# A change to a kernel

A Trainium2 kernel in raw Bass. Each change is traced through the code before it is run; then its result is given, and at the end why.

## The inputs

From the reference program:

~~~python
kernel_name = 'mk_sandwich_d1_jaxref_r8_8ca1ba'
_drawn_inputs = setup_inputs
def setup_inputs(seed: int=0):
    np.random.seed(seed)
    _w = jnp.asarray
    def _L0_attn_setup():
        import jax, jax.numpy as jnp
        import numpy as np
        key = jax.random.key(seed)
        k1, k2, k3, k4 = jax.random.split(key, 4)
        B, S, D_in, D_state, D_out = (8, 256, 128, 128, 128)
        x = jax.random.normal(k1, (B, S, D_in), dtype=jnp.float32)
        A = jax.random.uniform(k2, (D_state,), dtype=jnp.float32) * 0.1
        B_w = jax.random.uniform(k3, (D_state, D_in), dtype=jnp.float32, minval=-0.01, maxval=0.01)
        bound = 1.0 / np.sqrt(D_state)
        kw, kb = jax.random.split(k4)
        Wo = jax.random.uniform(kw, (D_out, D_state), dtype=jnp.float32, minval=-bound, maxval=bound)
        bo = jax.random.uniform(kb, (D_out,), dtype=jnp.float32, minval=-bound, maxval=bound)
        return {'x': x, 'A': A, 'B_w': B_w, 'Wo': Wo, 'bo': bo}
    _L0_attn_in = _L0_attn_setup()
    def _L0_ffn_setup():
        import jax, jax.numpy as jnp
        import numpy as np
        B, S, H = (2, 256, 128)
        E, I, K = (8, 512, 2)
        def _moe_forward(x, gate_w, wg, wu, wd):
            b, s, h = x.shape
            x_flat = x.reshape(-1, h)
            logits = x_flat @ gate_w.T
            top_v, top_i = jax.lax.top_k(logits, K)
            probs = jax.nn.softmax(top_v.astype(jnp.float32), axis=-1).astype(logits.dtype)
            one_hot = jax.nn.one_hot(top_i, E, dtype=probs.dtype)
            combine = jnp.einsum('tk,tke->et', probs, one_hot)
            def body(acc, ws):
                wge, wue, wde, we = ws
                hidden = jax.nn.silu(x_flat @ wge.T) * (x_flat @ wue.T)
                return (acc + we[:, None] * (hidden @ wde.T), None)
            out, _ = jax.lax.scan(body, jnp.zeros_like(x_flat), (wg, wu, wd, combine))
            return out.reshape(b, s, h)
        key = jax.random.key(seed)
        ks = jax.random.split(key, 5)
        scale_h = 1.0 / np.sqrt(H)
        scale_i = 1.0 / np.sqrt(I)
        x = jax.random.normal(ks[0], (B, S, H), dtype=jnp.float32)
        gate_w = jax.random.normal(ks[1], (E, H), dtype=jnp.float32) * scale_h
        wg = jax.random.normal(ks[2], (E, I, H), dtype=jnp.float32) * scale_h
        wu = jax.random.normal(ks[3], (E, I, H), dtype=jnp.float32) * scale_h
        wd = jax.random.normal(ks[4], (E, H, I), dtype=jnp.float32) * scale_i
        return {'x': x, 'gate_w': gate_w, 'wg': wg, 'wu': wu, 'wd': wd}
    _L0_ffn_in = _L0_ffn_setup()
    _d = {'L0_attn_x': _L0_attn_in['x'], 'L0_attn_A': _L0_attn_in['A'], 'L0_attn_B_w': _L0_attn_in['B_w'], 'L0_attn_Wo': _L0_attn_in['Wo'], 'L0_attn_bo': _L0_attn_in['bo'], 'L0_ffn_gate_w': _L0_ffn_in['gate_w'], 'L0_ffn_wg': _L0_ffn_in['wg'], 'L0_ffn_wu': _L0_ffn_in['wu'], 'L0_ffn_wd': _L0_ffn_in['wd']}
    _x0 = _d['L0_attn_x']
    _d['L0_attn_x'] = jax.random.normal(jax.random.fold_in(jax.random.key(seed), 1), (32, 256, 128), dtype=_x0.dtype)
    del _x0
    return _d
def setup_inputs(seed=0):
    import zlib
    import numpy as np
    out = dict(_drawn_inputs(seed))
    spreads = {}
    factors = {}
    for name, (base, spread) in spreads.items():
        noise = np.random.default_rng([zlib.crc32(name.encode()), seed]).standard_normal(out[name].shape)
        drawn = base * np.exp(spread * noise) if base else spread * noise
        out[name] = jnp.asarray(drawn.astype(out[name].dtype))
    for name, factor in factors.items():
        out[name] = (out[name] * factor).astype(out[name].dtype)
    return out
~~~

## The kernel

This version passes the check below. Parts that the changes do not touch are left out, as marked.

~~~python
from contextlib import ExitStack
import concourse.bass as bass
from concourse import mybir
F32 = mybir.dt.float32
F32R = mybir.dt.float32r
BF16 = mybir.dt.bfloat16
I32 = mybir.dt.int32
U32 = mybir.dt.uint32
ALU = mybir.AluOpType
ACT = mybir.ActivationFunctionType
AX = mybir.AxisListType
P = 128
EPS = 1e-5
def wait_for(eng, sem, value):
# ... lines 15 to 25 stand in the diff
        step(1, 1)
        lo = 2
    if lo < hi:
        with eng.Fori(lo // 2, hi // 2) as i:
            step(2 * i, 0)
            step(2 * i + 1, 1)
def build(nc, x, A, B_w, Wo, bo, gate_w, w_gate, w_up, w_down, out):
    NB, S, D = x.shape
    E, I, _ = w_gate.shape
    TPT = P // NB
    NT = S // TPT
    GT = 4
    NG = NT // GT
    NCH = 4
    GPC = NG // NCH
    IC = I // P
    NTOK = NT * P
# ... lines 43 to 48 stand in the diff
    x_sorted = nc.dram_tensor("x_sorted", [ROWS, D], F32, kind="Internal").ap()
    y_listed = nc.dram_tensor("y_listed", [MT * P, D], F32, kind="Internal").ap()
    ctx = ExitStack()
    with ctx:
        def sb(name, shape, dt=F32):
            return ctx.enter_context(nc.sbuf_tensor(name, shape, dt))
        def sem(name):
            return ctx.enter_context(nc.semaphore(name))
        ps = ctx.enter_context(nc.psum_tensor("ps", [P, 8, 512], F32))
        X = sb("X", [P, NT, D])
        H = sb("H", [P, NT, P])
# ... lines 60 to 64 left out
        ones_bf = sb("ones_bf", [P, P], BF16)
        ones_f = sb("ones_f", [P, P])
        below_f = sb("below_f", [E, E])
# ... lines 68 to 74 stand in the diff
        a_col = sb("a_col", [P, 1])
# ... lines 76 to 86 stand in the diff
        xeT_hi, xeT_lo = sb("xeT_hi", [P, 2, P], F32R), sb("xeT_lo", [P, 2, P], F32R)
        y_out = sb("y_out", [P, 2, D])
        xe = wstage[:, 0, :].rearrange("p (b d) -> p b d", b=XB)
        u_step = ps[:, 7, :]
        st = sb("st", [P, 2, GT, 6])
        mv = sb("mv", [P, 2, GT, 2])
        ve = sb("ve", [P, 2, GT])
        rs = sb("rs", [P, 2, GT])
# ... lines 95 to 108 left out
        pos = sb("pos", [P, 2, NT], I32)
        pos_w = sb("pos_w", [P, 2, 2, GT], I32)
        margin = sb("margin", [P, NT])
# ... lines 112 to 124 stand in the diff
        w_in = (w_in0, w_in1)
        pool_k, const_ok = sem("pool_k"), sem("const_ok")
        prep_t, prep_c = sem("prep_t"), sem("prep_c")
        w_t, w_hi_ok, w_lo_ok = sem("w_t"), sem("w_hi_ok"), sem("w_lo_ok")
        ln1_st, ln1_mv, ln1_ve, ln1_rs, ln1_x = (sem("ln1_" + n) for n in ("st", "mv", "ve", "rs", "x"))
        ln1_t, ln1_xT, bx_mm, bx_ok = sem("ln1_t"), sem("ln1_xT"), sem("bx_mm"), sem("bx_ok")
        u_ok, h_ok = sem("u_ok"), sem("h_ok")
        hs_ok, o_mm, o_st, o_mv, o_ve, o_rs, o_nm, o_n, x1_ok = (
            sem("o_" + n) for n in ("hs", "mm", "st", "mv", "ve", "rs", "nm", "n", "x1"))
        l2_st, l2_mv, l2_ve, l2_rs, l2_x, l2_t, l2_xT = (
            sem("l2_" + n) for n in ("st", "mv", "ve", "rs", "x", "t", "xT"))
# ... lines 136 to 158 stand in the diff
        def wg_parts(e):
            return [w[:, bass.ds(e * I, I)].rearrange("p (k i) -> p k i", k=IC) for w in (wg_hi, wg_lo)]
        def wu_parts(e):
            return [w[:, bass.ds(e * I, I)].rearrange("p (k i) -> p k i", k=IC) for w in (wu_hi, wu_lo)]
# ... lines 163 to 167 left out
        def _(sp):
            for c in range(NCH):
                for s in range(TPT):
                    sp.dma_start(X[s * NB:(s + 1) * NB, c * (NT // NCH):(c + 1) * (NT // NCH), :],
                                 x[:, c * (S // NCH) + s:(c + 1) * (S // NCH):TPT, :]).then_inc(x_in[c], 16)
                if c == 0:
                    sp.dma_start(small_w[:, 0, :], B_w).then_inc(small_in, 16)
                    sp.dma_start(small_w[:, 1, :], Wo).then_inc(small_in, 16)
# ... lines 176 to 181 stand in the diff
                    wait_for(sp, w_t, n - 1)
                    if which < 2:
                        src = w[bass.ds(e, 1), :, :].rearrange("a (k p) d -> p (a k) d", p=P)
                    else:
                        src = w[bass.ds(e, 1), :, :].rearrange("a d (k i) -> d (a k) i", i=P)
                    sp.dma_start(tiles4(wstage, u), src).then_inc(w_in[u], 16)
# ... lines 188 to 193 left out
            sp.wait_ge(w_t, NW)
            sp.wait_ge(tiles_ok, 1)
            sp.wait_ge(tailed, 16 * E)
            sp.wait_ge(fill_ok, 16 * E)
# ... lines 198 to 210 stand in the diff
                for b in range(XB):
                    load_rows(XB * i + b, b)
                    store_rows(XB * i + b - XB, b % 2)
            for b in range(XB):
                store_rows(MT - XB + b, b % 2)
            def store_out(g, u):
                sp.wait_ge(f_ok, g + 1)
                for s in range(TPT):
                    dst = out.rearrange("b (g t s) d -> g s b t d", t=GT, s=TPT)
                    sp.dma_start(dst[bass.ds(g, 1), s].rearrange("a b t d -> (a b) t d"),
                                 tiles4(tmp, u)[s * NB:(s + 1) * NB]).then_inc(out_ok[u], 16)
            in_pairs(sp, 0, NG, store_out)
            for u in range(2):
                sp.wait_ge(out_ok[u], 16 * TPT * NG // 2)
        @block.gpsimd
        def _(pool):
            pool.memset(ident[:], 0.0).then_inc(pool_k, 1)
            pool.memset(below[:], 0.0).then_inc(pool_k, 1)
            pool.memset(below_f[:], 0.0).then_inc(pool_k, 1)
            pool.memset(ones_bf[:], 1.0).then_inc(const_ok, 1)
# ... lines 231 to 236 stand in the diff
                               pattern=[[-1, P]], channel_multiplier=1).then_inc(const_ok, 1)
            pool.affine_select(out=below[:], in_=below[:], compare_op=ALU.is_ge, fill=1.0, base=0,
                               pattern=[[-1, P]], channel_multiplier=1).then_inc(const_ok, 1)
            pool.affine_select(out=below_f[:], in_=below_f[:], compare_op=ALU.is_ge, fill=1.0, base=0,
                               pattern=[[-1, E]], channel_multiplier=1).then_inc(const_ok, 1)
            iota = dict(allow_small_or_imprecise_dtypes=True)
            pool.iota(expert_id[:], [[0, GT], [1, E]], base=0, channel_multiplier=0, **iota).then_inc(const_ok, 1)
            pool.iota(expert_row[:], [[0, GT], [CAP, E]], base=0, channel_multiplier=0, **iota).then_inc(const_ok, 1)
            pool.iota(tile_no[:], [[1, MT]], base=0, channel_multiplier=0, **iota).then_inc(const_ok, 1)
# ... lines 246 to 252 stand in the diff
                def step(g, u):
                    pool.wait_ge(ready, g + 1)
                    pool.tensor_tensor(rs_[:, u, :], ve_[:, u, :], half[:], ALU.pow).then_inc(done, 1)
                return step
            in_pairs(pool, 0, NG, power(ve, rs, ln1_ve, ln1_rs))
            def route(g, u):
                pool.wait_ge(o_ve, g + 1)
                pool.tensor_tensor(rs[:, u, :], ve[:, u, :], half[:], ALU.pow).then_inc(o_rs, 1)
                pool.wait_ge(o_n, GT * g + GT)
                pool.tensor_tensor(X[:, bass.ds(GT * g, GT), :], X[:, bass.ds(GT * g, GT), :],
                                   tiles4(tmp, u), ALU.add).then_inc(x1_ok, 1)
# ... lines 264 to 266 left out
                pool.tensor_copy(pos[:, :, bass.ds(GT * g, GT)], pos_w[:, u, :, :]).then_inc(pos_kept, 1)
                for k in range(GT):
                    for c in range(2):
                        pool.indirect_dma_start(
                            out=x_sorted, out_offset=bass.IndirectOffsetOnAxis(
                                ap=pos_w[:, u, c, k:k + 1], axis=0),
                            in_=xh2[:, u, k * P:(k + 1) * P], in_offset=None,
                            bounds_check=ROWS - 1, oob_is_err=False).then_inc(scat[u], 16)
            in_pairs(pool, 0, NG, route)
            pool.wait_ge(tail_ok, 1)
            for e in range(E):
# ... lines 278 to 306 stand in the diff
            pe.transpose(ps[:, 0, 2 * P:2 * P + E], gate_in[:], ident[0:E, 0:E]).then_inc(prep_t, 1)
            pe.wait_ge(prep_c, 4)
            def bx_group(g, u):
# ... lines 310 to 316 left out
                pe.matmul(ps[:, 2 + u, :], BwT[:], tmp[:, u, :], start=True, stop=True).then_inc(bx_mm, 1)
# ... lines 318 to 329 left out
            def attend(g, u):
# ... lines 331 to 357 left out
                for k in range(GT - 1):
                    last = pe.matmul(rk[:, k + 1:GT, :], ones_bf[:],
                                     mem[:, u, k:k + 1, :].broadcast_to([P, GT - 1 - k, E]),
                                     start=False, stop=k == GT - 2)
                last.then_inc(rk_mm, 1)
            in_pairs(pe, 0, NG, attend)
            pe.wait_ge(ms_ok, NG)
# ... lines 365 to 376 stand in the diff
            def t_x(n, b, i):
                pe.wait_ge(xe_in[b], 16 * i + 16)
# ... lines 379 to 386 stand in the diff
                wait_for(pe, hid_ok, n - 1)
                for b, hi, lo in ((0, wg_hi, wg_lo), (2, wu_hi, wu_lo)):
                    acc = ps[:, b + u, :]
                    pe.matmul(acc, xeT_hi[:, u, :], hi[:, bass.ds(e * I, I)], start=True, stop=False)
                    pe.matmul(acc, xeT_hi[:, u, :], lo[:, bass.ds(e * I, I)], start=False, stop=False)
                    last = pe.matmul(acc, xeT_lo[:, u, :], hi[:, bass.ds(e * I, I)], start=False, stop=True)
                last.then_inc(gu_mm, 1)
# ... lines 394 to 400 left out
            def down(n, u, e):
                pe.wait_ge(hT_hi_ok, n + 1)
                pe.wait_ge(hT_lo_ok, n + 1)
                wait_for(pe, y_ok, n)
                for k in range(IC):
                    h, l = hT_hi[:, u, k * P:(k + 1) * P], hT_lo[:, u, k * P:(k + 1) * P]
                    pe.matmul(ps[:, 7, 0:2 * D], h, wd[:, bass.ds((e * IC + k) * 2 * D, 2 * D)],
                              start=k == 0, stop=False, skip_group_check=True)
# ... lines 409 to 438 stand in the diff
            act.activation(decay[:], a_col[:], ACT.Exp, scale=-1.0).then_inc(prep_c, 1)
            def bx_group(g, u):
                act.wait_ge(ln1_t, g + 1)
                wait_for(act, bx_mm, g - 1)
                act.copy(tmp[:, u, :], ps[:, u, :]).then_inc(ln1_xT, 1)
                act.wait_ge(bx_mm, g + 1)
                act.copy(H[:, bass.ds(GT * g, GT), :], tiles4(ps, 2 + u)).then_inc(bx_ok, 1)
            in_pairs(act, 0, NG, bx_group)
            for which, parts in enumerate((wg_parts, wu_parts, wd_parts)):
                def high(e, u, which=which, parts=parts):
                    act.wait_ge(w_t, which * E + e + 1)
                    act.copy(parts(e)[0], tiles4(ps, 4 + u)).then_inc(w_hi_ok, 1)
# ... lines 451 to 458 left out
            def attend(g, u):
# ... lines 460 to 464 left out
                for k in range(GT):
                    act.activation(tmp[:, u, k * P:(k + 1) * P], ps[:, 4 + u, k * P:(k + 1) * P], ACT.Identity,
                                   bias=nmr[:, u, k:k + 1], scale=rs[:, u, k:k + 1]).then_inc(o_n, 1)
# ... lines 468 to 494 left out
            with act.Fori(2, MT // 2) as i:
                for u in range(2):
                    n = 2 * i + u
                    xe_high(n, u)
                    hT_high(n - 2, u)
# ... lines 500 to 505 stand in the diff
            dve.tensor_scalar(a_col[:], a_col[:], 10.0, None, ALU.min).then_inc(prep_c, 1)
            dve.wait_ge(prep_t, 1)
            dve.tensor_copy(BwT[:], ps[:, 0, 0:P]).then_inc(prep_c, 1)
            dve.tensor_copy(WoT[:], ps[:, 0, P:2 * P]).then_inc(prep_c, 1)
            dve.tensor_copy(gateT[:], ps[:, 0, 2 * P:2 * P + E]).then_inc(prep_c, 1)
# ... lines 511 to 517 stand in the diff
                dve.tensor_scalar(ve_[:, u, :], mv_[:, u, :, 1], EPS, None, ALU.add).then_inc(s_ve, 1)
            def ln1(g, u):
                wait_for(dve, ln1_rs, g - 1)
                stats(lambda k: X[:, bass.ds(GT * g + k, 1), :], g, st, mv, ve, u, ln1_st, ln1_mv, ln1_ve)
                dve.wait_ge(ln1_rs, g + 1)
                wait_for(dve, ln1_t, g - 1)
                for k in range(GT):
                    dve.tensor_scalar(xT[:, u, k * P:(k + 1) * P], X[:, bass.ds(GT * g + k, 1), :],
                                      mv[:, u, k, 0:1], rs[:, u, k:k + 1],
                                      ALU.subtract, ALU.mult).then_inc(ln1_x, 1)
            for c in range(NCH):
                dve.wait_ge(x_in[c], 16 * TPT)
# ... lines 530 to 551 left out
            def attend(g, u):
# ... lines 553 to 555 left out
                dve.scalar_tensor_tensor(out=nmr[:, u, :], in0=mv[:, u, :, 0], scalar=-1.0, in1=rs[:, u, :],
                                         op0=ALU.mult, op1=ALU.mult).then_inc(o_nm, 1)
# ... lines 558 to 562 left out
                for k in range(GT):
                    dve.tensor_scalar(xh2[:, u, k * P:(k + 1) * P], X[:, bass.ds(GT * g + k, 1), :],
                                      mv2[:, u, k, 0:1], rs2[:, u, k:k + 1],
                                      ALU.subtract, ALU.mult).then_inc(l2_x, 1)
# ... lines 567 to 576 stand in the diff
                                  ALU.subtract).then_inc(mx_ok, 1)
                dve.wait_ge(mi_ok, GT * g + GT)
# ... lines 579 to 583 left out
                dve.tensor_tensor(mem[:, u, :, :], oh[:, u, 0, :, :], oh[:, u, 1, :, :], ALU.add).then_inc(mem_ok, 1)
                dve.wait_ge(mem_ok, g + 1)
                dve.tensor_reduce(gsum[:, u, :], mem[:, u, :, :].rearrange("p k e -> p e k"), AX.X,
                                  ALU.add).then_inc(gs_ok, 1)
# ... lines 588 to 590 left out
                dve.tensor_tensor(msum[:, u, :], gsum[:, u, :], msum[:, 1 - u, :], ALU.add).then_inc(ms_ok, 1)
                dve.wait_ge(rk_mm, g + 1)
                dve.tensor_tensor(rank[:, u, :, :], ps[:, 6 + u, 0:GT * E].rearrange("p (k e) -> p k e", k=GT),
                                  expert_row[:], ALU.add).then_inc(rk_ok, 1)
                dve.wait_ge(rk_ok, g + 1)
                for c in range(2):
                    dve.tensor_tensor(sel[:, u, c, :, :], oh[:, u, c, :, :], rank[:, u, :, :],
                                      ALU.mult).then_inc(sel_ok, 1)
                dve.wait_ge(sel_ok, 2 * g + 2)
# ... lines 600 to 666 stand in the diff
                dve.tensor_tensor(xeT_lo[:, u, :], ps[:, 6, 0:P], xeT_hi[:, u, :].bitcast(F32),
                                  ALU.subtract).then_inc(xe_lo, 1)
            def hidden(n, u):
                dve.wait_ge(silu_ok, n + 1)
                wait_for(dve, hT_t, n - 1)
                dve.tensor_tensor(hid[:, u, :], tmp[:, u, :], ps[:, 2 + u, :], ALU.mult).then_inc(hid_ok, 1)
            def hT_low(n, u):
                dve.wait_ge(hT_hi_ok, n + 1)
                wait_for(dve, y_mm, n - 1)
                dve.tensor_tensor(hT_lo[:, u, :], ps[:, 4 + u, :], hT_hi[:, u, :].bitcast(F32),
                                  ALU.subtract).then_inc(hT_lo_ok, 1)
# ... lines 678 to 700 left out
            hT_low(MT - 2, 0)
            y_copy(MT - 3, 1, MT // 2 - 2)
# ... lines 703 to 732 stand in the diff
            in_pairs(dve, 0, NG, finish)
_INS = ['L0_attn_x', 'L0_attn_A', 'L0_attn_B_w', 'L0_attn_Wo', 'L0_attn_bo', 'L0_ffn_gate_w',
# ... lines 735 to 752 left out
~~~

## The check

Each version is built for the chip and then run in the instruction-level simulator with its race detector on. The run must end, and the outputs must be finite and agree with the reference within bounds. A version can fail by a data race, a semaphore race, a deadlock, NaN or inf, wrong values, a read of memory that it has not written, or a refusal by the build. The simulator fills memory that was never written with NaN and refuses most reads of bytes that still belong to an earlier tile.

## Change 1, to the kernel above

~~~diff
--- before.py
+++ after.py
@@ -15,11 +15,14 @@
     if isinstance(value, int) and value <= 0:
         return
     eng.wait_ge(sem, value)
-def wait_apart(eng, settled, sem, value):
-    if not isinstance(value, int):
-        eng.lower_val(value)
+def wait_apart(eng, settled, *waits):
+    waits = [w for w in waits if not isinstance(w[1], int) or w[1] > 0]
+    for _, value in waits:
+        if not isinstance(value, int):
+            eng.lower_val(value)
     eng.wait_ge(settled, 1)
-    eng.wait_ge(sem, value)
+    for sem, value in waits:
+        eng.wait_ge(sem, value)
 def in_pairs(eng, lo, hi, step):
     if lo == 0:
         step(0, 0)
@@ -43,6 +46,7 @@
     CAP = NTOK + P
     MT = 2 * NTOK // P + E
     XB = 4
+    TPE = CAP // P
     SPARE = E * CAP
     ROWS = SPARE + E * P
     assert D == P and NB * TPT == P and NG % 2 == 0 and MT % XB == 0 and XB % 2 == 0 and I == GT * P
@@ -68,7 +72,8 @@
         half = sb("half", [P, GT])
         expert_id = sb("expert_id", [P, GT, E])
         expert_row = sb("expert_row", [P, GT, E])
-        tile_no = sb("tile_no", [E, MT])
+        tile_no = sb("tile_no", [P, MT])
+        eighths = sb("eighths", [1, MT // XB, XB])
         ecol = sb("ecol", [E, 2])
         tail_row = sb("tail_row", [P, E])
         decay = sb("decay", [P, 1])
@@ -76,11 +81,11 @@
         bo_row = sb("bo_row", [1, D])
         BwT, WoT = sb("BwT", [P, P]), sb("WoT", [P, P])
         gateT = sb("gateT", [P, E])
-        small_w = sb("small_w", [P, 2, P])
         gate_in = sb("gate_in", [E, P])
         wstage = sb("wstage", [P, 2, 512])
         xT = sb("xT", [P, 2, 512])
         tmp = sb("tmp", [P, 2, 512])
+        small_w = tmp[:, 1, 0:2 * P].rearrange("p (a i) -> p a i", a=2)
         xh2 = sb("xh2", [P, 2, 512])
         hid = sb("hid", [P, 2, 512])
         hT_hi, hT_lo = sb("hT_hi", [P, 2, 512], F32R), sb("hT_lo", [P, 2, 512], F32R)
@@ -112,13 +117,26 @@
         th = sb("th", [P, NT])
         prob = sb("prob", [P, 2, NT])
         tail = sb("tail", [P, E], I32)
-        cnt = sb("cnt", [E, 8])
-        cnt_i = sb("cnt_i", [E, 2], I32)
-        tb = sb("tb", [E, 4, MT])
-        tiles = sb("tiles", [1, 2, MT], I32)
+        tiles_of = sb("tiles_of", [P, E])
+        tiles_e = sb("tiles_e", [E, 1])
+        tiles_i = sb("tiles_i", [E, 1], I32)
+        level = sb("level", [E, TPE])
+        level_at = sb("level_at", [TPE, 1])
+        total = sb("total", [1, 3])
+        la, lb, lc, ld = (hid[0:n, h // 2, MT * (h % 2):MT * (h % 2) + MT] for h, n in enumerate((TPE, E, E, 1)))
+        rows = sb("rows", [1, MT], I32)
+        experts = sb("experts", [1, MT // XB], I32)
+        pk = sb("pk", [1, 2, MT // XB])
+        place_i = sb("place_i", [P, 2 * NT], I32)
+        place_t, place_e, place_n = (sb("place_" + n, [P, 2 * NT]) for n in ("t", "e", "n"))
+        pos_y = sb("pos_y", [P, 2, NT], I32)
+        last_i = sb("last_i", [P, NG], I32)
+        ratio = sb("ratio", [P, NT])
+        fst = sb("fst", [P, 2, GT, 6])
+        fmv = sb("fmv", [P, NT, 2])
+        fa, fb, fv = sb("fa", [P, NT]), sb("fb", [P, NT]), sb("fv", [P, NT])
+        halves = sb("halves", [P, NT])
         tail_i = sb("tail_i", [P, E], I32)
-        shift = sb("shift", [P, E])
-        pos_f, pos_y, pos_t = sb("pos_f", [P, 2 * NT]), sb("pos_y", [P, 2 * NT]), sb("pos_t", [P, 2 * NT])
         zero = sb("zero", [P, D])
         x_in = [sem(f"x_in{c}") for c in range(NCH)]
         small_in, w_in0, w_in1 = sem("small_in"), sem("w_in0"), sem("w_in1")
@@ -136,23 +154,25 @@
         lg_mm, lg_ok, mx_ok, mi_ok, oh_ok, mem_ok, gs_ok, ms_ok = (
             sem(n) for n in ("lg_mm", "lg_ok", "mx_ok", "mi_ok", "oh_ok", "mem_ok", "gs_ok", "ms_ok"))
         rk_mm, rk_ok, sel_ok, pos_ok = (sem(n) for n in ("rk_mm", "rk_ok", "sel_ok", "pos_ok"))
+        y_zero = sem("y_zero")
         pos_kept, pos_back = sem("pos_kept"), sem("pos_back")
         scat = [sem("scat0"), sem("scat1")]
-        yp, tl, ypos_ok = sem("yp"), sem("tl"), sem("ypos_ok")
+        tl, pl, wide = sem("tl"), sem("pl"), sem("wide")
         fill_ok = sem("fill_ok")
-        c_mm, c_ok, t_ok = sem("c_mm"), sem("c_ok"), sem("t_ok")
-        tiles_mm, tiles_ok, tail_ok, tailed = sem("tiles_mm"), sem("tiles_ok"), sem("tail_ok"), sem("tailed")
+        c_mm, l_ok = sem("c_mm"), sem("l_ok")
+        l_mm, tiles_ok, tail_ok, tailed = sem("l_mm"), sem("tiles_ok"), sem("tail_ok"), sem("tailed")
         xe_in = [sem(f"xe_in{b}") for b in range(XB)]
         xe_t, xe_hi, xe_lo = sem("xe_t"), sem("xe_hi"), sem("xe_lo")
         gu_mm, silu_ok, hid_ok, hT_t, hT_hi_ok, hT_lo_ok = (
             sem(n) for n in ("gu_mm", "silu_ok", "hid_ok", "hT_t", "hT_hi_ok", "hT_lo_ok"))
         y_mm, y_ok = sem("y_mm"), sem("y_ok")
         y_st = [sem("y_st0"), sem("y_st1")]
-        th_ok, pr_ok = sem("th_ok"), sem("pr_ok")
+        th_ok, pr_r, pr_ok = sem("th_ok"), sem("pr_r"), sem("pr_ok")
         gath = [sem("gath0"), sem("gath1")]
-        f_a, f_b, f_st, f_mv, f_ve, f_rs, f_n, f_ok = (
-            sem("f_" + n) for n in ("a", "b", "st", "mv", "ve", "rs", "n", "ok"))
+        mix_a, mixed = sem("mix_a"), sem("mixed")
+        f_st, f_mv, f_s, f_rs, f_n, f_ok = (sem("f_" + n) for n in ("st", "mv", "s", "rs", "n", "ok"))
         out_ok = [sem("out_ok0"), sem("out_ok1")]
+        CONSTANTS = 15 + XB
         NW = 3 * E
         def tiles4(buf, u):
             return buf[:, u, :].rearrange("p (k d) -> p k d", k=GT)
@@ -176,6 +196,11 @@
                     sp.dma_start(gate_in[:], gate_w).then_inc(small_in, 16)
                     sp.dma_start(bo_row[:], bo.rearrange("(a d) -> a d", a=1)).then_inc(small_in, 16)
                     sp.dma_start(a_col[:], A.rearrange("(d a) -> d a", a=1)).then_inc(small_in, 16)
+            sp.wait_ge(const_ok, CONSTANTS)
+            for k in range(MT // E):
+                sp.dma_start(y_listed[k * E * P:(k + 1) * E * P, :].rearrange("(a p) d -> p a d", p=P),
+                             zero[:].rearrange("p (a d) -> p a d", a=1).broadcast_to([P, E, D])
+                             ).then_inc(y_zero, 16)
             for which, w in enumerate((w_gate, w_up, w_down)):
                 def load(e, u, which=which, w=w):
                     n = which * E + e
@@ -198,13 +223,14 @@
             for u in range(2):
                 sp.wait_ge(scat[u], 16 * 2 * GT * NG // 2)
             def rows_of(n):
-                return sp.value_load(tiles[0:1, 0, bass.ds(n, 1)], min_val=0, max_val=ROWS - P)
+                return sp.value_load(rows[0:1, bass.ds(n, 1)], min_val=0, max_val=ROWS - P)
             def load_rows(n, b):
                 wait_for(sp, xe_t, n - XB + 1)
                 sp.dma_start(xe[:, b, :], x_sorted[bass.ds(rows_of(n), P), :]).then_inc(xe_in[b], 16)
             def store_rows(n, u):
                 sp.wait_ge(y_ok, n + 1)
                 sp.dma_start(y_listed[bass.ds(n * P, P), :], y_out[:, u, :]).then_inc(y_st[u], 16)
+            sp.wait_ge(y_zero, 16 * (MT // E))
             for b in range(XB):
                 load_rows(b, b)
             with sp.Fori(1, MT // XB) as i:
@@ -231,6 +257,7 @@
             pool.memset(ones_f[:], 1.0).then_inc(const_ok, 1)
             pool.memset(half[:], -0.5).then_inc(const_ok, 1)
             pool.memset(zero[:], 0.0).then_inc(const_ok, 1)
+            pool.memset(halves[:], -0.5).then_inc(const_ok, 1)
             pool.memset(msum[:], 0.0).then_inc(const_ok, 1)
             pool.wait_ge(pool_k, 3)
             pool.affine_select(out=ident[:], in_=ident[:], compare_op=ALU.not_equal, fill=1.0, base=0,
@@ -246,7 +273,9 @@
             pool.iota(ecol[:, 0:1], [[0, 1]], base=0, channel_multiplier=1, **iota).then_inc(const_ok, 1)
             pool.iota(ecol[:, 1:2], [[0, 1]], base=0, channel_multiplier=CAP, **iota).then_inc(const_ok, 1)
             pool.iota(tail_row[:], [[CAP, E]], base=0, channel_multiplier=1, **iota).then_inc(const_ok, 1)
-            pool.wait_ge(const_ok, 14)
+            for b in range(XB):
+                pool.memset(eighths[:, :, b], 8.0 ** b).then_inc(const_ok, 1)
+            pool.wait_ge(const_ok, CONSTANTS)
             for k in range(E):
                 pool.dma_start(x_sorted[SPARE + k * P:SPARE + (k + 1) * P, :], zero[:]).then_inc(fill_ok, 16)
             def power(ve_, rs_, ready, done):
@@ -278,29 +307,82 @@
                 pool.indirect_dma_start(
                     out=x_sorted, out_offset=bass.IndirectOffsetOnAxis(ap=tail[:, e:e + 1], axis=0),
                     in_=zero[:], in_offset=None, bounds_check=ROWS - 1, oob_is_err=False).then_inc(tailed, 16)
+            steps = [0]
+            def chained(ins):
+                steps[0] += 1
+                ins.then_inc(pl, 1)
+                pool.wait_ge(pl, steps[0])
+            va, vb = xT[:, 0, 0:2 * NT], xT[:, 0, 2 * NT:4 * NT]
+            flat = pos[:].rearrange("p c t -> p (c t)")
+            pool.wait_ge(pos_kept, NG)
             for u in range(2):
-                pool.wait_ge(y_st[u], 16 * MT // 2)
                 pool.wait_ge(scat[u], 16 * 2 * GT * NG // 2)
-            pool.wait_ge(ypos_ok, 1)
+            pool.wait_ge(wide, 1)
+            chained(pool.tensor_scalar(place_i[:], flat, 1.0 / P, (P - 1) / (2.0 * P), ALU.mult, ALU.subtract))
+            chained(pool.tensor_copy(place_t[:], place_i[:]))
+            chained(pool.memset(place_e[:], 0.0))
+            for e in range(1, E):
+                chained(pool.tensor_scalar(va, place_t[:], float(e * TPE), None, ALU.is_ge))
+                chained(pool.tensor_tensor(place_e[:], place_e[:], va, ALU.add))
+            chained(pool.tensor_scalar(va, place_e[:], float(TPE), None, ALU.mult))
+            chained(pool.tensor_tensor(vb, place_t[:], va, ALU.subtract))
+            chained(pool.memset(place_n[:], 0.0))
+            for e in range(E):
+                chained(pool.tensor_scalar(va, place_e[:], float(e), None, ALU.is_gt))
+                chained(pool.tensor_tensor(va, va, vb, ALU.add))
+                chained(pool.tensor_scalar(va, va, tiles_of[:, e:e + 1], None, ALU.min))
+                chained(pool.tensor_tensor(place_n[:], place_n[:], va, ALU.add))
+            chained(pool.partition_all_reduce(place_e[:], place_n[:], P, bass.bass_isa.ReduceOp.max))
+            width = 2 * NT
+            while width > NG:
+                if width == 2 * NT:
+                    one, two = place_e[:, 0:NT], place_e[:, NT:2 * NT]
+                else:
+                    one, two = (place_e[:, 0:width].rearrange("p (n h) -> p n h", h=2)[:, :, h] for h in range(2))
+                width //= 2
+                chained(pool.tensor_tensor(va[:, 0:width], two, one, ALU.subtract))
+                chained(pool.tensor_scalar(va[:, 0:width], va[:, 0:width], 0.0, None, ALU.max))
+                chained(pool.tensor_tensor(vb[:, 0:width], va[:, 0:width], one, ALU.add))
+                chained(pool.tensor_copy(place_e[:, 0:width], vb[:, 0:width]))
+            chained(pool.tensor_scalar(last_i[:], place_e[:, 0:NG], 0.5, 0.25, ALU.mult, ALU.subtract))
+            chained(pool.tensor_tensor(place_n[:], place_n[:], place_t[:], ALU.subtract))
+            chained(pool.tensor_scalar(place_n[:], place_n[:], float(P), None, ALU.mult))
+            chained(pool.tensor_tensor(pos_y[:].rearrange("p c t -> p (c t)"), place_n[:], flat, ALU.add))
+            pool.wait_ge(pr_ok, 3)
             def gather(g, u):
-                wait_for(pool, f_b, GT * (g - 1))
-                if not isinstance(g, int):
-                    pool.wait_ge(gath[u], 8 * 2 * GT * (g - u))
-                pool.tensor_copy(pos_w[:, u, :, :], pos[:, :, bass.ds(GT * g, GT)]).then_inc(pos_back, 1)
-                wait_apart(pool, const_ok, pos_back, g + 1)
-                for k in range(GT):
-                    for c, buf in enumerate((xh2, hid)):
+                half_last = pool.value_load(last_i[0:1, bass.ds(g, 1)], min_val=0, max_val=MT // 2 - 1)
+                wait_apart(pool, const_ok, (y_st[0], half_last * 16 + 16), (y_st[1], half_last * 16 + 16),
+                           (gath[u], 0 if isinstance(g, int) else 8 * 2 * GT * (g - u)), (mixed, g - 1))
+                pool.tensor_copy(pos_w[:, u, :, :], pos_y[:, :, bass.ds(GT * g, GT)]).then_inc(pos_back, 1)
+                wait_apart(pool, const_ok, (pos_back, g + 1))
+                for k in range(GT):
+                    for c, buf in enumerate((xh2, xT)):
                         pool.indirect_dma_start(
                             out=buf[:, u, k * P:(k + 1) * P], out_offset=None, in_=y_listed,
-                            in_offset=bass.IndirectOffsetOnAxis(
-                                ap=pos_w[:, u, c, k:k + 1], axis=0),
+                            in_offset=bass.IndirectOffsetOnAxis(ap=pos_w[:, u, c, k:k + 1], axis=0),
                             bounds_check=MT * P - 1, oob_is_err=False).then_inc(gath[u], 16)
-                pool.wait_ge(f_ve, g + 1)
-                pool.tensor_tensor(rs[:, u, :], ve[:, u, :], half[:], ALU.pow).then_inc(f_rs, 1)
-            in_pairs(pool, 0, NG, gather)
+            def mix(g, u):
+                pool.wait_ge(gath[u], 16 * 2 * GT if isinstance(g, int) else 8 * 2 * GT * (g - u) + 16 * 2 * GT)
+                pool.tensor_tensor(tiles4(xT, u), tiles4(xT, u),
+                                   ratio[:, bass.ds(GT * g, GT)].rearrange("p (k a) -> p k a", a=1)
+                                   .broadcast_to([P, GT, D]), ALU.mult).then_inc(mix_a, 1)
+                pool.wait_ge(mix_a, g + 1)
+                pool.tensor_tensor(H[:, bass.ds(GT * g, GT), :], tiles4(xT, u), tiles4(xh2, u),
+                                   ALU.add).then_inc(mixed, 1)
+            gather(0, 0)
+            gather(1, 1)
+            mix(0, 0)
+            with pool.Fori(1, NG // 2) as i:
+                gather(2 * i, 0)
+                mix(2 * i - 1, 1)
+                gather(2 * i + 1, 1)
+                mix(2 * i, 0)
+            mix(NG - 1, 1)
+            pool.wait_ge(f_s, 3)
+            pool.tensor_tensor(fv[:], fv[:], halves[:], ALU.pow).then_inc(f_rs, 1)
         @block.tensor
         def _(pe):
-            pe.wait_ge(const_ok, 14)
+            pe.wait_ge(const_ok, CONSTANTS)
             pe.wait_ge(small_in, 16 * 5)
             pe.transpose(ps[:, 0, 0:P], small_w[:, 0, :], ident[:])
             pe.transpose(ps[:, 0, P:2 * P], small_w[:, 1, :], ident[:])
@@ -365,12 +447,16 @@
             pe.wait_ge(rk_ok, NG)
             pe.matmul(ps[0:E, 0, 0:1], msum[:, 1, :], ones_bf[:, 0:1], start=True, stop=True)
             pe.matmul(ps[:, 0, E:2 * E], ones_bf[:], msum[:, 1, :], start=True, stop=True).then_inc(c_mm, 1)
-            pe.wait_ge(c_ok, 1)
-            pe.matmul(ps[0:E, 1, 0:1], below_f[:], cnt[:, 1:2], start=True, stop=True)
-            pe.matmul(ps[0:E, 1, 1:2], ones_f[0:E, 0:E], cnt[:, 1:2], start=True, stop=True).then_inc(c_mm, 1)
-            pe.wait_ge(t_ok, 1)
-            pe.matmul(ps[0:1, 2, 0:MT], ones_f[0:E, 0:1], tb[:, 2, :], start=True, stop=True)
-            pe.matmul(ps[0:1, 3, 0:MT], ones_f[0:E, 0:1], tb[:, 3, :], start=True, stop=True).then_inc(tiles_mm, 1)
+            pe.wait_ge(l_ok, 2)
+            pe.matmul(ps[0:TPE, 1, 0:1], level[:], ones_f[0:E, 0:1], start=True, stop=True)
+            pe.matmul(ps[0:1, 1, 2:3], ones_f[0:E, 0:1], tiles_e[:], start=True, stop=True).then_inc(l_mm, 1)
+            pe.wait_ge(l_ok, 3)
+            pe.matmul(ps[0:E, 2, 0:MT], ones_f[0:TPE, 0:E], la[:], start=True, stop=True).then_inc(l_mm, 1)
+            pe.wait_ge(l_ok, 5)
+            pe.matmul(ps[0:E, 3, 0:MT], ones_f[0:E, 0:E], lb[:], start=True, stop=False)
+            pe.matmul(ps[0:E, 3, 0:MT], below_f[:], lc[:], start=False, stop=True).then_inc(l_mm, 1)
+            pe.wait_ge(l_ok, 6)
+            pe.matmul(ps[0:1, 1, 4:4 + MT], ones_f[0:E, 0:1], la[0:E, :], start=True, stop=True).then_inc(l_mm, 1)
             pe.wait_ge(tiles_ok, 1)
             pe.wait_ge(w_lo_ok, NW)
             pe.wait_ge(w_hi_ok, NW)
@@ -379,8 +465,10 @@
                 wait_for(pe, xe_hi, n)
                 wait_for(pe, xe_lo, n)
                 pe.transpose(ps[:, 6, 0:P], xe[:, b, :], ident[:]).then_inc(xe_t, 1)
-            def expert_of(n):
-                return pe.value_load(tiles[0:1, 1, bass.ds(n, 1)], min_val=0, max_val=E - 1)
+            def experts_of(i):
+                packed = pe.value_load(experts[0:1, bass.ds(i, 1)], min_val=0, max_val=E ** (2 * XB - 1) - 1)
+                return [(packed // E ** j) % E for j in range(2 * XB - 1)]
+            assert E == 8
             def gate_up(n, u, e):
                 pe.wait_ge(xe_hi, n + 1)
                 pe.wait_ge(xe_lo, n + 1)
@@ -409,30 +497,32 @@
                     last = pe.matmul(ps[:, 7, 0:D], l, wd[:, bass.ds((e * IC + k) * 2 * D, D)],
                                      start=False, stop=k == IC - 1, skip_group_check=True)
                 last.then_inc(y_mm, 1)
+            first = experts_of(0)
             t_x(0, 0, 0)
-            gate_up(0, 0, expert_of(0))
+            gate_up(0, 0, first[3])
             t_x(1, 1, 0)
-            gate_up(1, 1, expert_of(1))
+            gate_up(1, 1, first[4])
             t_x(2, 2, 0)
             t_h(0, 0)
-            gate_up(2, 0, expert_of(2))
+            gate_up(2, 0, first[5])
             t_x(3, 3, 0)
             t_h(1, 1)
-            down(0, 0, expert_of(0))
-            gate_up(3, 1, expert_of(3))
+            down(0, 0, first[3])
+            gate_up(3, 1, first[6])
             with pe.Fori(1, MT // XB) as i:
+                listed = experts_of(i)
                 for b in range(XB):
                     n = XB * i + b
-                    now, before = expert_of(n), expert_of(n - 3)
                     t_x(n, b, i)
                     t_h(n - 2, b % 2)
-                    down(n - 3, 1 - b % 2, before)
-                    gate_up(n, b % 2, now)
+                    down(n - 3, 1 - b % 2, listed[b])
+                    gate_up(n, b % 2, listed[b + 3])
+            final = experts_of(MT // XB - 1)
             t_h(MT - 2, 0)
-            down(MT - 3, 1, expert_of(MT - 3))
+            down(MT - 3, 1, final[4])
             t_h(MT - 1, 1)
-            down(MT - 2, 0, expert_of(MT - 2))
-            down(MT - 1, 1, expert_of(MT - 1))
+            down(MT - 2, 0, final[5])
+            down(MT - 1, 1, final[6])
         @block.scalar
         def _(act):
             act.wait_ge(prep_c, 4)
@@ -500,6 +590,15 @@
                     silu(n, u)
             hT_high(MT - 2, 0)
             hT_high(MT - 1, 1)
+            act.wait_ge(f_s, 5)
+            def finish(g, u):
+                if not isinstance(g, int):
+                    act.wait_ge(out_ok[u], 8 * TPT * (g - u))
+                for k in range(GT):
+                    act.activation(tmp[:, u, k * P:(k + 1) * P], H[:, bass.ds(GT * g + k, 1), :], ACT.Identity,
+                                   bias=fb[:, bass.ds(GT * g + k, 1)],
+                                   scale=fa[:, bass.ds(GT * g + k, 1)]).then_inc(f_n, 1)
+            in_pairs(act, 0, NG, finish)
         @block.vector
         def _(dve):
             dve.wait_ge(small_in, 16 * 5)
@@ -511,7 +610,7 @@
             def stats(src, g, st_, mv_, ve_, u, s_st, s_mv, s_ve):
                 for k in range(GT):
                     dve.bn_stats(st_[:, u, k, :], src(k)).then_inc(s_st, 1)
-                wait_apart(dve, const_ok, s_st, GT * g + GT)
+                wait_apart(dve, const_ok, (s_st, GT * g + GT))
                 for k in range(GT):
                     dve.bn_aggr(mv_[:, u, k, :], st_[:, u, k, :]).then_inc(s_mv, 1)
                 dve.wait_ge(s_mv, GT * g + GT)
@@ -567,10 +666,10 @@
                 dve.wait_ge(lg_mm, g + 1)
                 dve.tensor_copy(lg[:, u, :, :], ps[:, 2 + u, 0:GT * E].rearrange("p (k e) -> p k e", k=GT)
                                 ).then_inc(lg_ok, 1)
-                wait_apart(dve, const_ok, lg_ok, g + 1)
+                wait_apart(dve, const_ok, (lg_ok, g + 1))
                 for k in range(GT):
                     dve.max(out=mx[:, u, k, :], in_=lg[:, u, k, :]).then_inc(mx_ok, 1)
-                wait_apart(dve, const_ok, mx_ok, (GT + 1) * g + GT)
+                wait_apart(dve, const_ok, (mx_ok, (GT + 1) * g + GT))
                 for k in range(GT):
                     dve.max_index(mi[:, u, k, :], mx[:, u, k, :], lg[:, u, k, :]).then_inc(mi_ok, 1)
                 dve.tensor_tensor(margin[:, bass.ds(GT * g, GT)], mx[:, u, :, 0], mx[:, u, :, 1],
@@ -600,67 +699,58 @@
                 wait_for(dve, pos_kept, g - 1)
                 with nc.allow_low_precision(reason="whole numbers below 2^24"):
                     dve.tensor_reduce(pos_w[:, u, :, :], sel[:, u, :, :, :], AX.X, ALU.add).then_inc(pos_ok, 1)
-            dve.wait_ge(const_ok, 14)
+            dve.wait_ge(const_ok, CONSTANTS)
             in_pairs(dve, 0, NG, attend)
+            steps = [0]
+            def chained(ins):
+                steps[0] += 1
+                ins.then_inc(tl, 1)
+                dve.wait_ge(tl, steps[0])
             dve.wait_ge(c_mm, 1)
-            cs = sem("cs")
-            dve.tensor_scalar(cnt_i[:, 0:1], ps[0:E, 0, 0:1], float(P - 1), None, ALU.add).then_inc(cs, 1)
             dve.tensor_tensor(tail[:], ps[:, 0, E:2 * E], tail_row[:], ALU.add).then_inc(tail_ok, 1)
-            dve.tensor_scalar(tail_i[:], ps[:, 0, E:2 * E], float(P - 1), None, ALU.add).then_inc(tl, 1)
-            dve.wait_ge(tl, 1)
-            dve.tensor_single_scalar(tail_i[:], tail_i[:], 7, ALU.arith_shift_right).then_inc(tl, 1)
-            dve.wait_ge(tl, 2)
-            dve.tensor_scalar(shift[:], tail_i[:], float(P), -float(CAP), ALU.mult, ALU.add).then_inc(tl, 1)
-            dve.wait_ge(cs, 1)
-            dve.tensor_single_scalar(cnt_i[:, 1:2], cnt_i[:, 0:1], 7, ALU.arith_shift_right).then_inc(cs, 1)
-            dve.wait_ge(cs, 2)
-            dve.tensor_copy(cnt[:, 1:2], cnt_i[:, 1:2]).then_inc(c_ok, 1)
-            dve.wait_ge(c_ok, 1)
-            dve.wait_ge(c_mm, 2)
-            dve.tensor_copy(cnt[:, 2:3], ps[0:E, 1, 0:1]).then_inc(cs, 1)
-            dve.tensor_tensor(cnt[:, 3:4], ps[0:E, 1, 0:1], cnt[:, 1:2], ALU.add).then_inc(cs, 1)
-            dve.tensor_copy(cnt[:, 6:7], ps[0:E, 1, 1:2]).then_inc(cs, 1)
-            dve.wait_ge(cs, 5)
-            dve.scalar_tensor_tensor(out=cnt[:, 4:5], in0=cnt[:, 2:3], scalar=-float(P), in1=ecol[:, 1:2],
-                                     op0=ALU.mult, op1=ALU.add).then_inc(cs, 1)
-            dve.tensor_scalar(cnt[:, 5:6], cnt[:, 6:7], -float(P), float(SPARE), ALU.mult, ALU.add
-                              ).then_inc(cs, 1)
-            dve.tensor_scalar(tb[:, 0, :], tile_no[:], cnt[:, 2:3], None, ALU.is_ge).then_inc(cs, 1)
-            dve.wait_ge(cs, 8)
-            dve.scalar_tensor_tensor(out=tb[:, 1, :], in0=tile_no[:], scalar=cnt[:, 3:4], in1=tb[:, 0, :],
-                                     op0=ALU.is_lt, op1=ALU.mult).then_inc(cs, 1)
-            dve.tensor_scalar(tb[:, 2, :], tile_no[:], float(P), cnt[:, 4:5], ALU.mult, ALU.add).then_inc(cs, 1)
-            dve.wait_ge(cs, 10)
-            dve.tensor_tensor(tb[:, 2, :], tb[:, 2, :], tb[:, 1, :], ALU.mult).then_inc(cs, 1)
-            dve.tensor_scalar(tb[:, 3, :], tb[:, 1, :], ecol[:, 0:1], None, ALU.mult).then_inc(cs, 1)
-            dve.tensor_scalar(tb[0:1, 0, :], tile_no[0:1, :], cnt[0:1, 6:7], None, ALU.is_ge).then_inc(cs, 1)
-            dve.wait_ge(cs, 13)
-            dve.tensor_scalar(tb[0:1, 1, :], tile_no[0:1, :], float(P), cnt[0:1, 5:6], ALU.mult,
-                              ALU.add).then_inc(cs, 1)
-            dve.wait_ge(cs, 14)
-            dve.tensor_tensor(tb[0:1, 1, :], tb[0:1, 1, :], tb[0:1, 0, :], ALU.mult).then_inc(cs, 1)
-            dve.wait_ge(cs, 15)
-            dve.tensor_tensor(tb[0:1, 2, :], tb[0:1, 2, :], tb[0:1, 1, :], ALU.add).then_inc(t_ok, 1)
-            dve.wait_ge(tiles_mm, 1)
-            dve.tensor_copy(tiles[:, 0, :], ps[0:1, 2, 0:MT]).then_inc(cs, 1)
-            dve.wait_ge(cs, 16)
-            dve.tensor_copy(tiles[:, 1, :], ps[0:1, 3, 0:MT]).then_inc(tiles_ok, 1)
+            chained(dve.tensor_scalar(tiles_i[:], ps[0:E, 0, 0:1], float(P - 1), None, ALU.add))
+            chained(dve.tensor_single_scalar(tiles_i[:], tiles_i[:], 7, ALU.arith_shift_right))
+            dve.tensor_copy(tiles_e[:], tiles_i[:]).then_inc(l_ok, 1)
+            dve.wait_ge(l_ok, 1)
+            dve.tensor_scalar(level[:], tile_no[0:E, 0:TPE], tiles_e[:, 0:1], None, ALU.min).then_inc(l_ok, 1)
+            chained(dve.tensor_scalar(tail_i[:], ps[:, 0, E:2 * E], float(P - 1), None, ALU.add))
+            chained(dve.tensor_single_scalar(tail_i[:], tail_i[:], 7, ALU.arith_shift_right))
+            dve.tensor_copy(tiles_of[:], tail_i[:]).then_inc(wide, 1)
+            dve.wait_ge(l_mm, 1)
+            chained(dve.tensor_copy(total[:, 0:1], ps[0:1, 1, 2:3]))
+            chained(dve.tensor_copy(level_at[:], ps[0:TPE, 1, 0:1]))
+            dve.tensor_scalar(la[:], tile_no[0:TPE, :], level_at[:, 0:1], None, ALU.is_ge).then_inc(l_ok, 1)
+            dve.wait_ge(l_mm, 2)
+            dve.tensor_scalar(lb[:], ps[0:E, 2, 0:MT], -1.0, tiles_e[:, 0:1], ALU.add, ALU.min).then_inc(l_ok, 1)
+            dve.tensor_scalar(lc[:], ps[0:E, 2, 0:MT], -1.0, tiles_e[:, 0:1], ALU.add, ALU.is_lt).then_inc(l_ok, 1)
+            chained(dve.tensor_scalar(ld[:], ps[0:1, 2, 0:MT], float(P), -float(P), ALU.mult, ALU.add))
+            dve.wait_ge(l_mm, 3)
+            dve.tensor_tensor(la[0:E, :], ps[0:E, 3, 0:MT], tile_no[0:E, :], ALU.is_le).then_inc(l_ok, 1)
+            chained(dve.tensor_scalar(total[:, 1:2], total[:, 0:1], -float(P), float(SPARE), ALU.mult, ALU.add))
+            chained(dve.tensor_scalar(lb[0:1, :], tile_no[0:1, :], float(P), total[:, 1:2], ALU.mult, ALU.add))
+            chained(dve.tensor_scalar(lc[0:1, :], tile_no[0:1, :], total[:, 0:1], None, ALU.is_lt))
+            chained(dve.tensor_tensor(ld[:], ld[:], lb[0:1, :], ALU.subtract))
+            dve.wait_ge(l_mm, 4)
+            chained(dve.tensor_scalar(la[0:1, :], ps[0:1, 1, 4:4 + MT], -1.0, None, ALU.add))
+            chained(dve.scalar_tensor_tensor(out=ld[:], in0=la[0:1, :], scalar=float(CAP), in1=ld[:],
+                                             op0=ALU.mult, op1=ALU.add))
+            chained(dve.tensor_tensor(ld[:], ld[:], lc[0:1, :], ALU.mult))
+            chained(dve.tensor_tensor(rows[:], ld[:], lb[0:1, :], ALU.add))
+            four = la[0:1, :].rearrange("p (i b) -> p i b", b=XB)
+            chained(dve.tensor_tensor(ld[:].rearrange("p (i b) -> p i b", b=XB), four, eighths[:], ALU.mult))
+            chained(dve.tensor_reduce(pk[:, 0, :], ld[:].rearrange("p (i b) -> p i b", b=XB), AX.X, ALU.add))
+            chained(dve.tensor_tensor(pk[:, 1, :], pk[:, 0, :], four[:, :, 0], ALU.subtract))
+            chained(dve.tensor_scalar(pk[:, 1, :], pk[:, 1, :], 1.0 / E, None, ALU.mult))
+            chained(dve.tensor_scalar(pk[:, 0, :], pk[:, 0, :], float(E ** 3), None, ALU.mult))
+            chained(dve.tensor_copy(experts[:, 0:1], pk[:, 0, 0:1]))
+            dve.tensor_tensor(experts[:, 1:], pk[:, 0, 1:], pk[:, 1, 0:MT // XB - 1], ALU.add).then_inc(tiles_ok, 1)
             dve.wait_ge(th_ok, 1)
             dve.tensor_scalar(prob[:, 0, :], th[:], 0.5, 0.5, ALU.mult, ALU.add).then_inc(pr_ok, 1)
             dve.tensor_scalar(prob[:, 1, :], th[:], -0.5, 0.5, ALU.mult, ALU.add).then_inc(pr_ok, 1)
-            dve.wait_ge(pos_kept, NG)
-            dve.tensor_copy(pos_f[:], pos[:].rearrange("p c t -> p (c t)")).then_inc(yp, 1)
-            dve.wait_ge(yp, 1)
-            dve.wait_ge(tl, 3)
-            dve.tensor_copy(pos_y[:], pos_f[:]).then_inc(yp, 1)
-            for e in range(1, E):
-                dve.wait_ge(yp, 2 * e)
-                dve.tensor_scalar(pos_t[:], pos_f[:], float(e * CAP), shift[:, e - 1:e], ALU.is_ge,
-                                  ALU.mult).then_inc(yp, 1)
-                dve.wait_ge(yp, 2 * e + 1)
-                dve.tensor_tensor(pos_y[:], pos_y[:], pos_t[:], ALU.add).then_inc(yp, 1)
-            dve.wait_ge(yp, 2 * E)
-            dve.tensor_copy(pos[:].rearrange("p c t -> p (c t)"), pos_y[:]).then_inc(ypos_ok, 1)
+            dve.wait_ge(pr_ok, 2)
+            dve.reciprocal(ratio[:], prob[:, 0, :]).then_inc(pr_r, 1)
+            dve.wait_ge(pr_r, 1)
+            dve.tensor_tensor(ratio[:], ratio[:], prob[:, 1, :], ALU.mult).then_inc(pr_ok, 1)
             def xe_low(n, u):
                 dve.wait_ge(xe_hi, n + 1)
                 wait_for(dve, gu_mm, n - 1)
@@ -703,30 +793,27 @@
             hT_low(MT - 1, 1)
             y_copy(MT - 2, 0, MT // 2 - 1)
             y_copy(MT - 1, 1, MT // 2 - 1)
-            dve.wait_ge(pr_ok, 2)
+            def final_stats(g, u):
+                dve.wait_ge(mixed, g + 1)
+                wait_for(dve, f_mv, GT * (g - 1))
+                for k in range(GT):
+                    dve.bn_stats(fst[:, u, k, :], H[:, bass.ds(GT * g + k, 1), :]).then_inc(f_st, 1)
+                wait_apart(dve, const_ok, (f_st, GT * g + GT))
+                for k in range(GT):
+                    dve.bn_aggr(fmv[:, bass.ds(GT * g + k, 1), :], fst[:, u, k, :]).then_inc(f_mv, 1)
+            in_pairs(dve, 0, NG, final_stats)
+            dve.wait_ge(f_mv, GT * NG)
+            dve.tensor_tensor(fa[:], prob[:, 0, :], prob[:, 0, :], ALU.mult).then_inc(f_s, 1)
+            dve.wait_ge(f_s, 1)
+            dve.tensor_tensor(fv[:], fa[:], fmv[:, :, 1], ALU.mult).then_inc(f_s, 1)
+            dve.wait_ge(f_s, 2)
+            dve.tensor_scalar(fv[:], fv[:], EPS, None, ALU.add).then_inc(f_s, 1)
+            dve.wait_ge(f_rs, 1)
+            dve.tensor_tensor(fa[:], prob[:, 0, :], fv[:], ALU.mult).then_inc(f_s, 1)
+            dve.wait_ge(f_s, 4)
+            dve.scalar_tensor_tensor(out=fb[:], in0=fmv[:, :, 0], scalar=-1.0, in1=fa[:],
+                                     op0=ALU.mult, op1=ALU.mult).then_inc(f_s, 1)
             def finish(g, u):
-                if isinstance(g, int):
-                    dve.wait_ge(gath[u], 16 * 2 * GT)
-                else:
-                    dve.wait_ge(gath[u], 8 * 2 * GT * (g - u) + 16 * 2 * GT)
-                    dve.wait_ge(out_ok[u], 8 * TPT * (g - u))
-                for k in range(GT):
-                    c = slice(k * P, (k + 1) * P)
-                    dve.tensor_scalar(tmp[:, u, c], xh2[:, u, c], prob[:, 0, bass.ds(GT * g + k, 1)], None,
-                                      ALU.mult).then_inc(f_a, 1)
-                dve.wait_ge(f_a, GT * g + GT)
-                for k in range(GT):
-                    c = slice(k * P, (k + 1) * P)
-                    dve.scalar_tensor_tensor(out=tmp[:, u, c], in0=hid[:, u, c],
-                                             scalar=prob[:, 1, bass.ds(GT * g + k, 1)], in1=tmp[:, u, c],
-                                             op0=ALU.mult, op1=ALU.add).then_inc(f_b, 1)
-                dve.wait_ge(f_b, GT * g + GT)
-                stats(lambda k: tmp[:, u, k * P:(k + 1) * P], g, st, mv, ve, u, f_st, f_mv, f_ve)
-                dve.wait_ge(f_rs, g + 1)
-                for k in range(GT):
-                    c = slice(k * P, (k + 1) * P)
-                    dve.tensor_scalar(tmp[:, u, c], tmp[:, u, c], mv[:, u, k, 0:1], rs[:, u, k:k + 1],
-                                      ALU.subtract, ALU.mult).then_inc(f_n, 1)
                 dve.wait_ge(f_n, GT * g + GT)
                 dve.tensor_tensor(tiles4(tmp, u), tiles4(tmp, u), X[:, bass.ds(GT * g, GT), :],
                                   ALU.add).then_inc(f_ok, 1)
~~~

### Trace

1. The diff, hunk by hunk.
- `wait_apart` takes several (sem, value) pairs and drops integers at or below 0.
- `TPE` is new. `tile_no` grows to [P, MT], and `eighths` is new.
- `small_w` becomes a view of `tmp[:, 1, 0:256]`.
- The `tb`/`cnt`/`tiles` buffers go. Views `la..ld` of `hid`, plus `rows`, `experts`, `pk`, `place_*`, `last_i`, `ratio`, `fst`, `fmv`, `fa/fb/fv` and `halves` arrive.
- Semaphores `y_zero, pl, wide, l_ok, l_mm, mix_a, mixed, pr_r, f_s` are new, and `CONSTANTS = 15 + XB`.
- SP zero-fills `y_listed` and reads `rows`.
- Pool adds constants, a `chained` placement computation, `gather` on `xh2`/`xT`, `mix` into `H`, and one pow.
- PE gets four new list matmuls in banks 1, 2, 3, 1, and packed experts.
- ACT gets `finish`. DVE gets the list arithmetic, `ratio`, `final_stats` and a short `finish`.

2. Sizes: NB=32, S=256, TPT=4, NT=64, NG=16, CAP=8320, MT=136, TPE=65, SPARE=66560, ROWS=67584. The old count was 14 `const_ok` increments. `halves` makes 15 and four `eighths` memsets make 19, which equals `CONSTANTS`.

3. Is `small_w` overwritten too early? ACT writes `tmp[:, 1, :]` in `bx_group(1,1)`, behind `act.wait_ge(prep_c, 4)`. The fourth increment is the `gateT` copy, which follows `prep_t` on the last transpose. The Trainium skill's TensorE page has matmuls complete in program order, so both reads of `small_w` are over. Closed.

4. List, first half. `level[e,l]=min(l, tiles_e)`, and its matmul with ones gives the start of each level. `l_ok` runs tiles_e 1, level 2, la 3, lb 4, lc 5, la 6; PE waits 2, 3, 5, 6. `l_mm` runs 1 to 4 and DVE waits on each. `la[0:E]` is rewritten after `l_mm` 3, so PE's read of `la` is over. Bank 1 is rewritten after `l_ok` 6, later than the chained `total` and `level_at` reads. `lb[0:1]` and `lc[0:1]` are rewritten after `l_mm` 3.

5. List, values. Bank 2 holds L+1. `below_f` is 1 where p<j, so bank 3 holds start_L plus the active experts before e. The count of entries at or below n is e+1. A listed tile gives e*CAP + L*128. For n at or above the total, `lc` is 0 and the row is SPARE+(n-total)*128, with total at least 128, so at most 67456 = ROWS-P. In bounds.

6. Packed experts: `experts[i]` = 512 times chunk i's four digits, plus digits 1..3 of chunk i-1. `down(n-3)` uses `listed[b]`: for b=0 that is tile 4(i-1)+1, digit 0; for b=3 it is 4i, digit 3. `gate_up` uses digit b+3. `final[4..6]` are tiles 133, 134, 135. The largest value, 8^7-1, is below 2^24. Correct.

7. `hid` as scratch: DVE's `hidden(0,0)` waits for `silu_ok`, which needs `gu_mm`, behind the list matmuls on PE. Closed on the printed lines.

8. Placement on Pool: `place_n` = sum over e of min(l + [e<e0], tiles_e), the same order as step 5. `wide` covers `tiles_of`, `pos_kept` covers `pos`, and each op waits on `pl`. The widths go 128, 64, 32, 16 = NG, and adjacent pairs fold to the four tiles of a group. The offsets (127/256 and 0.25) suit a cast that rounds to nearest; the Trainium skill does not say how the cast rounds. `pos_y` = n*128 + row within the tile.

9. Partial gathers: `half_last` = h, and both `y_st` semaphores are awaited at 16(h+1), which covers tiles 0..2h+1. `y_zero` is awaited by SP before any `store_rows`, so the fills precede the stores. The wait that keeps only one store in flight per `y_st` would sit in the left-out part of `y_copy`.

10. Gather reuse: at g, `mixed >= g-1` means mix g-2 has read `xh2[u]` and `xT[u]`. `gath[u] >= 64(g-u)` means the old `pos_w[u]` readers are finished. At g=2 that is 128, all eight DMAs of g=0. Pool's own scratch in `xT` is chained. Correct.

11. Does `mix` wait for its own gathers? The line is `pool.wait_ge(gath[u], 16 * 2 * GT if isinstance(g, int) else 8 * 2 * GT * (g - u) + 16 * 2 * GT)`.
- `mix(0, 0)`: integer, waits 128 = 8 DMAs * 16. Right.
- i=1: `mix(2*i-1, 1)` has g=1, waits 0+128, right. `mix(2*i, 0)` has g=2, waits 128+128=256, right.
- i=4: `mix(7, 1)` waits 64*6+128=512, four gathers on u=1 (1, 3, 5, 7). Right.
- i=7: `gather(14,0)`, `mix(13,1)` waits 64*12+128=896, seven groups. Then `gather(15,1)` is issued and `mix(14,0)` waits `gath[0] >= 1024`.
- After the loop: `mix(NG - 1, 1)` passes the Python integer 15. The branch for integers gives 128, while eight groups on u=1 need 1024.

12. Does anything else order group 15's gathers before that mix? `gath[1]` was already at 896 or more from `mix(13,1)`, so the wait for 128 is met at once. `mix(14,0)` waits only on `gath[0]`, a different semaphore. The Trainium skill's DMA page says only the full completion count shows landed data, and `gath[0]` counts only gathers issued before group 15's, so it says nothing of group 15's. `mix_a` and `mixed` count only Pool's work. So the multiply reads and writes `xT[:, 1, :]` in place, and the add reads `xh2[:, 1, :]`, while eight indirect DMAs of group 15 write those bytes. Over 0 to NG, `in_pairs` passed integers only for 0 and 1, so the branch was right there; here the tail call breaks it.

13. The rest. `ratio` is p1/p0 and `pr_ok` 3 covers it. `f_s` runs 1 to 5 with waits 1, 2, 3 (Pool), 4 and 5 (ACT). `fst` reuse waits f_mv >= 4(g-1). ACT `finish` waits out_ok 32(g-u), right for g=2 (64), and `in_pairs` gives it integers only for 0 and 1. The scaled form p0*mixed with (p0²var+EPS)^-0.5 matches the layer norm.

14. Weighing: the one firm fault is the last `mix`. It is unordered on every schedule, since no wait anywhere requires more than 896 on `gath[1]` before the accesses. Wrong values in group 15 would be a consequence, but the race detector meets the unordered DMA write and Pool access first. The left-out `y_copy` wait and the cast rounding are lesser doubts. The forecast is a data race on `xT`/`xh2` slot 1.

Verdict before the run: it fails with a data race (chance of passing: 4 in 100).

### Result

The version was refused by the build.

~~~text
AssertionError: tensor_tensor on nc.gpsimd: an integer add needs in0, in1 and out of one dtype, got dt.float32, dt.int32 and dt.int32 (neuron-cc: NCC_EBIR028 "Integer TensorTensor operation add requires matching dtypes for all operands"); convert first, or use nc.vector.tensor_tensor
  line 837, in kernel: build(nc, *args)
  line 251, in build: @block.gpsimd
  line 350, in _: chained(pool.tensor_tensor(pos_y[:].rearrange("p c t -> p (c t)"), place_n[:], flat, ALU.add))
~~~

## Trying a fix

The message refuses the Pool add into `pos_y`: its inputs are float32 and int32 and its output is int32. `place_n` is built by `sb("place_" + n, ...)` with the default F32, `flat` views `pos`, which is I32, and `pos_y` is I32. The change moved this sum to Pool, where an integer add needs one dtype. A repair can convert first. `place_i` is I32, has the same [P, 2 * NT] shape and is free once `place_t` is copied, so it can take the whole-number offsets; the add then runs in int32 throughout. The other printed Pool `tensor_tensor` calls use F32 buffers. The refusal came before any run, so the fault of step 11 still stands behind it: the integer branch makes `mix(NG - 1, 1)` wait for 128 instead of 1024. The general count also gives 128 for groups 0 and 1, so the branch goes.

~~~diff
--- before.py
+++ after.py
@@ -348,5 +348,6 @@
             chained(pool.tensor_tensor(place_n[:], place_n[:], place_t[:], ALU.subtract))
             chained(pool.tensor_scalar(place_n[:], place_n[:], float(P), None, ALU.mult))
-            chained(pool.tensor_tensor(pos_y[:].rearrange("p c t -> p (c t)"), place_n[:], flat, ALU.add))
+            chained(pool.tensor_copy(place_i[:], place_n[:]))
+            chained(pool.tensor_tensor(pos_y[:].rearrange("p c t -> p (c t)"), place_i[:], flat, ALU.add))
             pool.wait_ge(pr_ok, 3)
             def gather(g, u):
@@ -363,5 +364,5 @@
                             bounds_check=MT * P - 1, oob_is_err=False).then_inc(gath[u], 16)
             def mix(g, u):
-                pool.wait_ge(gath[u], 16 * 2 * GT if isinstance(g, int) else 8 * 2 * GT * (g - u) + 16 * 2 * GT)
+                pool.wait_ge(gath[u], 8 * 2 * GT * (g - u) + 16 * 2 * GT)
                 pool.tensor_tensor(tiles4(xT, u), tiles4(xT, u),
                                    ratio[:, bass.ds(GT * g, GT)].rearrange("p (k a) -> p k a", a=1)
~~~

The add now has int32 on all three operands, and `chained` orders the copy into `place_i` after its last reader and before the add. No buffer is added. The offsets are whole multiples of 128, so their cast loses nothing. The last mix waits for all eight groups on `gath[1]`. The build had not yet reached the TensorE, ScalarE and VectorE blocks, so the packed expert arithmetic could still be refused, and the cast rounding for `place_i` remains a doubt. A pass is somewhat more likely. Chance of passing: 64 in 100.

The patched version passed the check.

The run confirms that the patched version builds and passes; it was not run on a chip. The int32 copy cures the refusal and gives up nothing of the change but one more Pool instruction. The new wait in `mix` adds only the order that group 15 needs. The two hunks ran together, so neither was tested alone, and no run showed a race from the old wait. Moving the sum to VectorE would be another mend, as the message offers.

## Why change 1 failed

An integer `tensor_tensor` add on Pool needs in0, in1 and out of one dtype. The rule comes from the message. The GPSIMD page of the Trainium skill describes the exact integer add for inputs and output all of one 32-bit integer dtype. Before the change these sums ran on VectorE over `pos_f`, `pos_t` and `pos_y`, all F32, and a final `tensor_copy` put the result into the int32 `pos`.

The wait in `mix` falls under a second rule, found by the code and not by a run: a count on a semaphore that several groups share must include every earlier group.

On a chip. The build refuses this version, so no program exists and nothing reaches a chip.

The trace in hindsight. Step 8 went wrong. It checked the order and the values of the placement chain, left the rounding of the cast open, and ended with "`pos_y` = n*128 + row within the tile" without setting the three dtypes of that add side by side, though the printed declarations give them. The GPSIMD page's condition for the integer add was a reason to question the line, though only the message states the refusal.

Steps 11 and 12 found a separate defect by sound arithmetic, the wait in `mix(NG - 1, 1)`. The patched version waits for `8 * 2 * GT * (g - u) + 16 * 2 * GT` at every g. The failing version was never simulated, so no run showed the race. Step 14 ranked it first, although a refusal by the build comes before any simulation.

Step 1 miscounts the list matmuls: the diff adds six, in four groups that each end in one `l_mm` increment, with two matmuls in each of the first and third groups. The slip does not bear on the refusal.

To carry over. When a change moves arithmetic to Pool or turns a buffer from float to int32, write down the dtype of in0, in1 and out for each `tensor_tensor` add that touches it, before tracing any ordering: a Pool integer add is refused unless all three match.
